# A change to a kernel

A Trainium2 kernel in Tile. Each change is traced through the code before it is run; then its result is given, and at the end why.

## The inputs

The reference program's inputs, by name, type and shape:

~~~text
x: float32 [16, 128, 256]
ctx_2048: float32 [16, 128, 256]
mask_BxS2_bk0: bool [16, 128]
L0_xattn_wq: float32 [256, 256]
L0_xattn_bq: float32 [256]
L0_xattn_wkv: float32 [512, 256]
L0_xattn_bkv: float32 [512]
L0_xattn_wp: float32 [256, 256]
L0_xattn_bp: float32 [256]
L0_ffn_attn_norm_w: float32 [256]
L0_ffn_q_w: float32 [2048, 256]
L0_ffn_k_w: float32 [512, 256]
L0_ffn_v_w: float32 [512, 256]
L0_ffn_o_w: float32 [256, 2048]
L0_ffn_q_norm_w: float32 [128]
L0_ffn_k_norm_w: float32 [128]
L0_ffn_ffn_norm_w: float32 [256]
L0_ffn_gate_w: float32 [8, 256]
L0_ffn_wg: float32 [8, 176, 256]
L0_ffn_wu: float32 [8, 176, 256]
L0_ffn_wd: float32 [8, 256, 176]
L1_ffn_w_gate: float32 [1024, 256]
L1_ffn_w_up: float32 [1024, 256]
L1_ffn_w_down: float32 [256, 1024]
L1_ffn_subln_weight: float32 [1024]
L2_xattn_q_w: float32 [256, 256]
L2_xattn_q_b: float32 [256]
L2_xattn_k_w: float32 [256, 256]
L2_xattn_k_b: float32 [256]
L2_xattn_v_w: float32 [256, 256]
L2_xattn_v_b: float32 [256]
L2_xattn_k_img_w: float32 [256, 256]
L2_xattn_k_img_b: float32 [256]
L2_xattn_v_img_w: float32 [256, 256]
L2_xattn_v_img_b: float32 [256]
L2_xattn_o_w: float32 [256, 256]
L2_xattn_o_b: float32 [256]
L2_xattn_norm_q_w: float32 [256]
L2_xattn_norm_k_w: float32 [256]
L2_xattn_norm_k_img_w: float32 [256]
L2_ffn_A: float32 [64, 16, 256]
L2_ffn_B: float32 [64, 256, 16]
L2_ffn_W: float32 [256, 256]
L2_ffn_bias: float32 [256]
L3_xattn_Wq: float32 [256, 256]
L3_xattn_bq: float32 [256]
L3_xattn_Wkv: float32 [256, 512]
L3_xattn_bkv: float32 [512]
L3_xattn_Wp: float32 [256, 256]
L3_xattn_bp: float32 [256]
L3_ffn_gate_w: float32 [8, 256]
L3_ffn_expert_gate: float32 [8, 176, 256]
L3_ffn_expert_up: float32 [8, 176, 256]
L3_ffn_expert_down: float32 [8, 256, 176]
L3_ffn_shared_gate: float32 [352, 256]
L3_ffn_shared_up: float32 [352, 256]
L3_ffn_shared_down: float32 [256, 352]
~~~

## The kernel

This version passes the check below. Parts that the changes do not touch are left out, as marked.

~~~python
from contextlib import contextmanager
import numpy as np
import concourse.bacc as bacc
import concourse.bass as bass
import concourse.tile as tile
from concourse import mybir
from concourse.bass_utils import run_bass_kernel_spmd
from concourse.masks import make_identity
F32 = mybir.dt.float32
BF16 = mybir.dt.bfloat16
F16 = mybir.dt.float16
I16 = mybir.dt.int16
# ... lines 13 to 16 left out
AX = mybir.AxisListType
PSUM = bass.MemoryType.PSUM
P = 128
NT = 16
D = 256
NH = 16
T = NT * P
# ... lines 24 to 26 left out
class Net:
# ... lines 28 to 31 left out
        self.ps = self.tag = None
        self.setup()
    def setup(self):
# ... lines 35 to 40 left out
        self.mhalf = c.tile([P, NH], F32, name="mhalf")
# ... lines 42 to 53 left out
        self.causal = c.tile([P, P], F32, name="causal")
        nc.gpsimd.memset(self.causal, 0.0)
        nc.gpsimd.affine_select(self.causal, self.causal, pattern=[[-1, P]], compare_op=ALU.is_ge,
                                fill=NEG, base=0, channel_multiplier=1)
        self.x = [c.tile([P, D], F32, name=f"x{t}", tag=f"x{t}") for t in range(NT)]
        self.ctxT = c.tile([P, 2, T], F32, name="ctxT")
    def load_x(self):
        for t in range(NT):
# ... lines 62 to 72 left out
    def rows(self, name, tag, cols=None):
        a = self.i[name]
        if cols is not None:
            a = a[cols]
        n = a.shape[0]
        t = self.w.tile([P, n], F32, name=f"r_{name}", tag=tag)
        self.nc.sync.dma_start(t, a.partition_broadcast(P))
        return t
    def cols(self, name, tag):
        n = self.i[name].shape[0] // P
        t = self.w.tile([P, n], F32, name=f"c_{name}", tag=tag)
        self.nc.sync.dma_start(t, self.i[name].rearrange("(c p) -> p c", p=P))
        return t
    @contextmanager
    def stream(self, name, bufs=2, small=3):
# ... lines 88 to 93 stand in the diff
    def s(self, n=1, name="sm", dtype=F32):
        return self.small.tile([P, n], dtype, name=name, tag=f"{name}{n}")
    @contextmanager
    def psum(self, **bufs):
        with self.tc.tile_pool(name="psum", bufs=1, space=PSUM) as self.ps:
            self.bufs = bufs
            yield
            self.ps = None
    def bank(self, shape, tag, name, dtype=F32):
        return self.ps.tile(shape, dtype, name=name, tag=tag, bufs=self.bufs[tag])
    def mm(self, shape, name="mm", dtype=F32):
        return self.bank(shape, self.tag or "mm", name, dtype)
    def tp(self, shape, name="tp", dtype=F32):
        return self.bank(shape, self.tag or ("tp" if "tp" in self.bufs else "mm"), name, dtype)
    def sc(self, shape, name="sc", dtype=F32):
        return self.bank(shape, "sc", name, dtype)
    def rpow(self, out, in_, scale, eps):
# ... lines 111 to 113 left out
        nc.gpsimd.tensor_scalar(v, in_, scale, eps, ALU.mult, ALU.add)
# ... lines 115 to 117 left out
        st = self.small.tile([P, 6], F32, name="ln_st", tag="ln_st")
        nc.vector.bn_stats(st, self.x[t])
        mv = self.small.tile([P, 2], F32, name="ln_mv", tag="ln_mv")
# ... lines 121 to 123 left out
        h = pool.tile([P, D], F32, name="ln_h", tag="ln_h")
        nc.vector.tensor_scalar(h, self.x[t], mv[:, 0:1], r, ALU.subtract, ALU.mult)
        return h
    def sumsq(self, in_, pool, n=D, junk=None):
# ... lines 128 to 130 left out
        self.nc.scalar.activation(junk, in_, AF.Square, accum_out=ss)
        return ss
    def transposed(self, src, n, pool, name, scale=None, shift=None, dtype=F32, tag=None, bufs=None):
        nc = self.nc
        out = pool.tile([P, n, P], dtype, name=name, tag=tag or name, **({"bufs": bufs} if bufs else {}))
        for j0 in range(0, n, 4):
            m = min(4, n - j0)
            ps = self.tp([P, m, P])
            for j in range(m):
                nc.tensor.transpose(ps[:, j, :], src[:, (j0 + j) * P:(j0 + j + 1) * P], self.ident)
            if scale is not None:
                for j in range(m):
                    nc.vector.tensor_scalar(out[:, j0 + j, :], ps[:, j, :],
                                            scale[:, j0 + j:j0 + j + 1], None, ALU.mult)
            elif shift is not None:
                nc.vector.tensor_scalar(out[:, j0:j0 + m, :], ps, shift, None, ALU.add)
            elif (j0 // 4) % 2 == 0:
                nc.scalar.copy(out[:, j0:j0 + m, :], ps)
            else:
                nc.vector.tensor_copy(out[:, j0:j0 + m, :], ps)
        return out
    def matmul_acc(self, ps, pairs):
        n = len(pairs)
        for j, (a, b) in enumerate(pairs):
            self.nc.tensor.matmul(ps, a, b, start=(j == 0), stop=(j == n - 1))
    def quant(self, src, n, pool, name, floor=1e-8):
        nc = self.nc
        am = self.s(1, "am")
        nc.vector.tensor_reduce(am, src, AX.X, ALU.max, apply_absolute_value=True)
        sc = self.s(1, "qs")
        nc.vector.tensor_scalar(sc, am, 1.0 / 127.0, floor, ALU.mult, ALU.max)
        r = self.s(1, "qr")
        nc.vector.reciprocal(r, sc)
        v = pool.tile([P, n], F32, name="qv", tag=f"qv{n}")
        nc.vector.tensor_scalar(v, src, r, MAGIC, ALU.mult, ALU.add)
# ... lines 166 to 172 stand in the diff
            nc.gpsimd.tensor_tensor(kx, kT[oc].unsqueeze(1).to_broadcast([P, 4, P]),
                                    self.hmask[:, hs].unsqueeze(2).to_broadcast([P, 4, P]), ALU.mult)
            ps = self.mm([P, 4, P], "scores")
            nc.tensor.matmul(ps, qT[:, oc, :], kx, start=True, stop=True)
            mx = self.s(4, "mx")
            nc.vector.tensor_reduce(mx, ps, AX.X, ALU.max)
# ... lines 179 to 184 stand in the diff
        rz = self.s(NH, "rz")
        nc.vector.reciprocal(rz, av[:, :, 16])
        o = pool.tile([P, NH, 16], F32, name="o", tag="o")
# ... lines 188 to 194 stand in the diff
        return v
    def quant_weight(self, name, pool, tag):
        nc = self.nc
        w = self.load(name, [P, 2, D], "x1", "(c p) i -> p c i", p=P)
        am = self.s(2, "wam")
        nc.vector.tensor_reduce(am, w, AX.X, ALU.max, apply_absolute_value=True)
        s = self.s(2, "ws")
        nc.vector.tensor_scalar(s, am, 1.0 / 127.0, 1e-8, ALU.mult, ALU.max)
        r = self.s(2, "wr")
        nc.vector.reciprocal(r, s)
        v = pool.tile([P, 2, D], F32, name="wv", tag="wv")
        wT = self.w.tile([P, 2, D], BF16, name=f"{name}T", tag=f"{tag}T")
        sb = self.w.tile([P, D], F32, name=f"{name}s", tag=f"{tag}s")
        bc = pool.tile([P, 2, P], F32, name="wbc", tag="wbc")
        ps = self.tp([P, 2, D], "wtp")
        pb = self.mm([P, D], "wsb")
        for oc in range(2):
            nc.vector.tensor_scalar(v[:, oc, :], w[:, oc, :], r[:, oc:oc + 1], MAGIC, ALU.mult, ALU.add)
            for ic in range(2):
                nc.tensor.transpose(ps[:, ic, oc * P:(oc + 1) * P], v[:, oc, ic * P:(ic + 1) * P], self.ident)
            nc.vector.tensor_scalar(bc[:, oc, :], self.ones, s[:, oc:oc + 1], None, ALU.mult)
            nc.tensor.matmul(pb[:, oc * P:(oc + 1) * P], bc[:, oc, :], self.ident, start=True, stop=True)
        nc.vector.tensor_scalar(wT, ps, -MAGIC, None, ALU.add)
        nc.vector.tensor_copy(sb, pb)
        return wT, sb
    def l0_xattn_weights(self):
        w = {}
        with self.tc.tile_pool(name="l0x_q", bufs=1) as pool:
            w["q"], w["sq"] = self.quant_weight("L0_xattn_wq", pool, "l0q")
            w["p"], w["sp"] = self.quant_weight("L0_xattn_wp", pool, "l0p")
        w["kv"] = self.load("L0_xattn_wkvT", [P, 2, 512], "x2", "(c p) o -> p c o", p=P)
        w["bq"], w["bp"] = self.rows("L0_xattn_bq", "b0"), self.rows("L0_xattn_bp", "b1")
        w["bv"] = self.rows("L0_xattn_bkv", "b2", slice(D, 2 * D))
        w["bk"] = self.cols("L0_xattn_bkv", "bc0")
        return w
    def l0_xattn(self, t, w, pool):
        nc = self.nc
        ctx = [self.ctxT[:, ic, t * P:(t + 1) * P] for ic in range(2)]
# ... lines 233 to 239 stand in the diff
        self.matmul_acc(ps, [(ctx[ic], w["kv"][:, ic, D:]) for ic in range(2)])
# ... lines 241 to 253 stand in the diff
        y = pool.tile([P, D], F32, name="y", tag="q")
        nc.vector.scalar_tensor_tensor(y, ps, so, w["sp"], ALU.mult, ALU.mult)
        nc.gpsimd.tensor_tensor(self.x[t], self.x[t], w["bp"], ALU.add)
        nc.gpsimd.tensor_tensor(self.x[t], self.x[t], y, ALU.add)
    def moe_weights(self, layer, ne):
        n, tail = divmod(ne * 176, P)
        wgu = self.load(f"{layer}_wgu", [P, 2, ne, 352], "mgu", "(c p) (e n) -> p c e n", p=P, n=352)
        wd = self.w.tile([P, n + (tail > 0), D], F32, name=f"w_{layer}_wd", tag="md")
        src = self.i[f"{layer}_wd"]
        self.nc.sync.dma_start(wd[:, :n, :], src[:n * P].rearrange("(c p) d -> p c d", p=P))
        if tail:
            self.nc.sync.dma_start(wd[:tail, n, :], src[n * P:])
        gate = self.load(f"{layer}_gateT", [P, 2, 8], "gate", "(c p) e -> p c e", p=P)
        return gate, wgu, wd
    def moe(self, hT, weights, ne, eps, pool, abufs=2):
# ... lines 269 to 272 left out
        ps = self.mm([P, 8], "logits")
        self.matmul_acc(ps, [(hT[:, ic, :], gate[:, ic, :]) for ic in range(2)])
        nm = self.s(1, "nm")
        nc.vector.tensor_reduce(nm, ps, AX.X, ALU.max, negate=True)
        p, z = self.s(8, "gp"), self.s(1, "gz")
        nc.scalar.activation(p, ps, AF.Exp, bias=nm, accum_out=z)
        rz = self.s(1, "grz")
        nc.vector.reciprocal(rz, z)
        nc.vector.tensor_scalar(p, p, rz, None, ALU.mult)
# ... lines 282 to 285 left out
        fidx = self.s(2, "gfidx")
        nc.vector.tensor_copy(fidx, idx[:, :2])
        den, w = self.s(1, "gden"), self.s(2, "gw")
        nc.vector.tensor_scalar(den, top[:, 0:1], top[:, 1:2], eps, ALU.add, ALU.add)
        nc.vector.reciprocal(den, den)
        nc.vector.tensor_scalar(w, top[:, :2], den, 0.5, ALU.mult, ALU.mult)
        comb, one = pool.tile([P, ne], F32, name="comb", tag="comb"), self.s(8, "gone")
        nc.vector.tensor_scalar(comb[:, :8], self.iota[:, :8], fidx[:, 0:1], w[:, 0:1], ALU.is_equal, ALU.mult)
        nc.vector.tensor_scalar(one, self.iota[:, :8], fidx[:, 1:2], w[:, 1:2], ALU.is_equal, ALU.mult)
        nc.vector.tensor_tensor(comb[:, :8], comb[:, :8], one, ALU.add)
        if ne > 8:
            nc.gpsimd.memset(comb[:, 8:], 0.5)
        n, tail = divmod(width, P)
        act = pool.tile([P, (n + (tail > 0)) * P], F32, name="act", tag="act", bufs=abufs)
# ... lines 300 to 305 stand in the diff
            nc.scalar.activation(a, gu[:, :inner], AF.Tanh, scale=0.5)
# ... lines 307 to 312 stand in the diff
        if tail:
            pairs.append((aT[:tail, n, :], wd[:tail, n, :]))
        self.matmul_acc(out, pairs)
        return out
    def l0_ffn_weights(self, pool):
        nc, w = self.nc, {}
        w["q"] = self.load("L0_ffn_qT", [P, 2, 2048], "wa", "(c p) n -> p c n", p=P)
        w["kv"] = self.load("L0_ffn_kvT", [P, 2, 1024], "wc", "(c p) n -> p c n", p=P)
        w["o"] = self.load("L0_ffn_oT", [P, 16, D], "wb", "(c p) n -> p c n", p=P)
        w["an"], w["fn"] = self.cols("L0_ffn_attn_norm_w", "bc1"), self.cols("L0_ffn_ffn_norm_w", "bc2")
        qn, kn = self.rows("L0_ffn_q_norm_w", "b3"), self.rows("L0_ffn_k_norm_w", "b4")
        cs = self.load("rope", [P, 2, 64], "rope", pool=pool)
        ct, st = (pool.tile([P, 2, P], F32, name=n, tag=n) for n in ("ct", "st"))
        for j, n in enumerate((qn, kn)):
# ... lines 327 to 332 left out
        w["moe"] = self.moe_weights("L0_ffn", 8)
        return w
    def rotated(self, ps, w, j, pool):
        nc = self.nc
        x = ps.rearrange("p (h d) -> p h d", d=P)
        rot = pool.tile([P, 4, P], F32, name="rot", tag="rot")
        nc.scalar.activation(rot, x, AF.Square)
        s, n = self.s(4, "s4"), self.s(4, "n4")
        nc.vector.tensor_reduce(s, rot, AX.X, ALU.add)
        self.rpow(n, s, 1.0 / P, 1e-6)
        r = pool.tile([P, 4, P], F32, name="r", tag="r")
        rot = pool.tile([P, 4, P], F32, name="rot", tag="rot")
        ct, st = (w[c][:, j, :].unsqueeze(1).to_broadcast([P, 4, P]) for c in ("ct", "st"))
        nc.vector.tensor_tensor(r, x, ct, ALU.mult)
        nc.vector.tensor_tensor(rot[:, :, :64], x[:, :, 64:], st[:, :, :64], ALU.mult)
# ... lines 348 to 354 stand in the diff
        ss, n = self.sumsq(h, pool, junk=hn), self.s(1, "n")
# ... lines 356 to 427 stand in the diff
        with tc.tile_pool(name="l1x_w", bufs=1) as wp, tc.tile_pool(name="l1x", bufs=2) as pool:
            mask = wp.tile([P, NT, P], U8, name="mask", tag="mask")
            nc.sync.dma_start(mask, self.i["mask"].partition_broadcast(P))
            for t in range(NT):
                ctx = self.load("ctx", [P, D], "ctx", pool=pool, src=self.i["ctx"][t])
                m = pool.tile([P, P], F32, name="m", tag="m")
                nc.gpsimd.tensor_copy(m, mask[:, t, :])
                valid = self.s(1, "valid")
                nc.vector.tensor_reduce(valid, m, AX.X, ALU.max)
                neg = pool.tile([P, P], F32, name="neg", tag="neg")
                nc.gpsimd.tensor_scalar(neg, m, -1.0, -NEG, ALU.add, ALU.mult)
                h = self.layernorm(t, pool)
                hT = self.transposed(h, 2, pool, "hT")
                ps = self.mm([P, P], "scores")
                self.matmul_acc(ps, [(hT[:, c, :], self.ctxT[:, c, t * P:(t + 1) * P]) for c in range(2)])
# ... lines 443 to 445 left out
                nm, z, rz = self.s(1, "nm"), self.s(1, "z"), self.s(1, "rz")
                nc.vector.tensor_reduce(nm, s, AX.X, ALU.max, negate=True)
                nc.scalar.activation(s, s, AF.Exp, bias=nm, accum_out=z)
                nc.vector.reciprocal(rz, z)
                nc.vector.tensor_tensor(rz, rz, valid, ALU.mult)
                pT = self.transposed(s, 1, pool, "pT")
                ps = self.mm([P, D], "read")
                nc.tensor.matmul(ps, pT[:, 0, :], ctx, start=True, stop=True)
                nc.vector.scalar_tensor_tensor(self.x[t], ps, rz, self.x[t], ALU.mult, ALU.add)
    def l1_ffn(self):
        nc, tc = self.nc, self.tc
        W = 1024
        subln = self.rows("L1_ffn_subln_weight", "b4k")
        with tc.tile_pool(name="l1f", bufs=2) as pool:
# ... lines 460 to 463 left out
            for j, w in enumerate(raw):
                nc.vector.tensor_reduce(sums[:, j:j + 1], w, AX.XY, ALU.add, apply_absolute_value=True)
            ps = self.mm([P, 3], "wtot")
# ... lines 467 to 470 left out
            nc.vector.reciprocal(r, mean)
            tern = []
            for j, w in enumerate(raw):
# ... lines 474 to 478 left out
                tern.append(q)
            wg, wu, wd = tern
            for t in range(NT):
                h = self.layernorm(t, pool)
                sx, hT = self.quant(h, D, pool, "hT", 1e-5 / 127.0)
                gate, up = self.sc([P, W], "gate"), self.sc([P, W], "up")
                for ps, w in ((gate, wg), (up, wu)):
                    for n in range(0, W, 512):
                        self.matmul_acc(ps[:, n:n + 512], [(hT[:, c, :], w[:, c, n:n + 512]) for c in range(2)])
                cg, cu = self.s(1, "cg"), self.s(1, "cu")
                nc.vector.tensor_scalar(cg, sx, mean[:, 0:1], None, ALU.mult)
                nc.vector.tensor_scalar(cu, sx, mean[:, 1:2], None, ALU.mult)
                relu = pool.tile([P, W], F32, name="relu", tag="relu")
                nc.scalar.activation(relu, gate, AF.Relu, scale=cg)
# ... lines 493 to 495 left out
                ss, n = self.sumsq(a, pool, W), self.s(1, "n")
                self.rpow(n, ss, 1.0 / W, 1e-6)
                nc.vector.scalar_tensor_tensor(a, a, n, subln, ALU.mult, ALU.mult)
                sa, aT = self.quant(a, W, pool, "aT", 1e-5 / 127.0)
                ps = self.mm([P, D], "down")
                self.matmul_acc(ps, [(aT[:, c, :], wd[:, c, :]) for c in range(8)])
                cd = self.s(1, "cd")
                nc.vector.tensor_scalar(cd, sa, mean[:, 2:3], None, ALU.mult)
                nc.vector.scalar_tensor_tensor(self.x[t], ps, cd, self.x[t], ALU.mult, ALU.add)
    def l2_xattn(self):
        nc, tc = self.nc, self.tc
        qw = self.load("L2_xattn_qT", [P, 2, D], "x1", "(c p) n -> p c n", p=P)
        kvw = self.load("L2_xattn_kvT", [P, 2, 2 * D], "x2", "(c p) n -> p c n", p=P)
        ow = self.load("L2_xattn_oT", [P, 2, D], "x3", "(c p) n -> p c n", p=P)
# ... lines 510 to 516 stand in the diff
                k = pool.tile([P, D], F32, name="k", tag="k")
                nc.vector.tensor_tensor(k, ps[:, :D], kb, ALU.add)
                ss, n = self.sumsq(k, pool), self.s(1, "n")
                self.rpow(n, ss, 1.0 / D, 1e-6)
                nc.gpsimd.tensor_scalar(k, k, n, None, ALU.mult)
                kT = self.transposed(k, 2, pool, "kT", scale=kn)
                h = self.layernorm(t, pool)
                hT = self.transposed(h, 2, pool, "hT")
                ps = self.mm([P, D], "q")
                self.matmul_acc(ps, [(hT[:, c, :], qw[:, c, :]) for c in range(2)])
                q = pool.tile([P, D], F32, name="q", tag="q")
                nc.vector.tensor_tensor(q, ps, qb, ALU.add)
                ss, qs = self.sumsq(q, pool), self.s(1, "qs")
# ... lines 530 to 541 stand in the diff
        aw = self.load("L2_ffn_AT", [P, 2, A * R], "wc", "(c p) n -> p c n", p=P)
        bw = self.load("L2_ffn_B", [P, 8, D], "md", "(c p) n -> p c n", p=P)
        ww = self.load("L2_ffn_WT", [P, 2, D], "x1", "(c p) n -> p c n", p=P)
        bias = self.rows("L2_ffn_bias", "b0")
        with tc.tile_pool(name="l2f", bufs=2) as pool:
            for t in range(NT):
                h = self.layernorm(t, pool)
                hT = self.transposed(h, 2, pool, "hT")
                vecs = self.sc([P, A, R], "vecs")
                flat = vecs.rearrange("p a r -> p (a r)")
                for n in range(0, A * R, 512):
                    self.matmul_acc(flat[:, n:n + 512], [(hT[:, c, :], aw[:, c, n:n + 512]) for c in range(2)])
                sq = pool.tile([P, A, R], F32, name="sq", tag="sq")
                nc.scalar.activation(sq, vecs, AF.Square)
                ss = pool.tile([P, A], F32, name="ss", tag="ss")
                nc.vector.tensor_reduce(ss, sq, AX.X, ALU.add)
# ... lines 558 to 565 left out
                rb = routes.unsqueeze(2).to_broadcast([P, A, R])
# ... lines 567 to 569 left out
                nc.vector.tensor_reduce(v, z.rearrange("p a r -> p r a"), AX.X, ALU.add)
                nc.vector.tensor_scalar(v, v, 1.0 / (K * K), None, ALU.mult)
                z = pool.tile([P, A, R], F32, name="z", tag="z")
                nc.gpsimd.tensor_tensor(z, rb, v.unsqueeze(1).to_broadcast([P, A, R]), ALU.mult)
                zT = self.transposed(z.rearrange("p a r -> p (a r)"), 8, pool, "zT")
                ps = self.mm([P, D], "out")
                self.matmul_acc(ps, [(hT[:, c, :], ww[:, c, :]) for c in range(2)]
                                + [(zT[:, c, :], bw[:, c, :]) for c in range(8)])
                nc.gpsimd.tensor_tensor(self.x[t], self.x[t], bias, ALU.add)
                nc.vector.tensor_tensor(self.x[t], ps, self.x[t], ALU.add)
    def quant_heads(self, src, pool):
        nc = self.nc
        v = src.rearrange("p (h d) -> p h d", d=16)
        am, sc, r = self.s(NH, "ham"), self.s(NH, "hs"), self.s(NH, "hr")
        nc.vector.tensor_reduce(am, v, AX.X, ALU.max, apply_absolute_value=True)
        nc.vector.tensor_scalar(sc, am, 1.0 / 127.0, 1e-8, ALU.mult, ALU.max)
        nc.vector.reciprocal(r, sc)
        nc.gpsimd.tensor_tensor(v, v, r.unsqueeze(2).to_broadcast([P, NH, 16]), ALU.mult)
        nc.gpsimd.tensor_scalar(src, src, MAGIC, None, ALU.add)
        return v, sc
    def transposed_heads(self, src, out):
        ps = self.tp([P, 8, P], "htp", BF16)
        for j in range(8):
            self.nc.tensor.transpose(ps[:, j, :], src[:, 2 * j:2 * j + 2, :].rearrange("p h d -> p (h d)"), self.identb)
        self.nc.scalar.copy(out, ps)
    def l3_kv(self):
# ... lines 596 to 604 left out
        v = self.w.tile([P, NT, D], BF16, name="v_int", tag="wc")
        sv = self.w.tile([P, 2], F32, name="sv", tag="sv")
        with tc.tile_pool(name="l3k", bufs=2) as pool, tc.tile_pool(name="l3v", bufs=1) as vp:
            for t in range(NT):
                ps = self.mm([P, D], "k")
# ... lines 610 to 614 left out
                nc.vector.tensor_tensor(kh, kh, sk.unsqueeze(2).to_broadcast([P, NH, 16]), ALU.mult)
                parts = pool.tile([P, NH, 64], BF16, name="parts", tag="parts")
# ... lines 617 to 624 left out
            for oc in range(2):
                for n in range(0, T, 512):
                    ps = self.mm([P, 512], "vT")
                    self.matmul_acc(ps, [(kvw[:, c, D + oc * P:D + (oc + 1) * P], self.ctxT[:, c, n:n + 512])
                                         for c in range(2)])
                    nc.scalar.activation(vT[:, oc, n:n + 512], ps, AF.Identity, bias=vb[:, 2 + oc:3 + oc])
            am, r = self.s(2, "vam"), self.s(2, "vr")
            nc.vector.tensor_reduce(am, vT, AX.X, ALU.max, apply_absolute_value=True)
            nc.vector.tensor_scalar(sv, am, 1.0 / 127.0, 1e-8, ALU.mult, ALU.max)
            nc.vector.reciprocal(r, sv)
            vi = vp.tile([P, 2, T], BF16, name="vi", tag="vi")
            for oc in range(2):
                nc.vector.tensor_scalar(vT[:, oc, :], vT[:, oc, :], r[:, oc:oc + 1], MAGIC, ALU.mult, ALU.add)
                nc.gpsimd.tensor_scalar(vi[:, oc, :], vT[:, oc, :], -MAGIC, None, ALU.add)
            for t in range(0, NT, 4):
                ps = self.tp([P, 4, D], "vtp", BF16)
                for j in range(4):
                    for oc in range(2):
                        nc.tensor.transpose(ps[:, j, oc * P:(oc + 1) * P],
                                            vi[:, oc, (t + j) * P:(t + j + 1) * P], self.identb)
                nc.scalar.copy(v[:, t:t + 4, :], ps)
        return qw, ow, qb, ob, kst, v, sv
    def l3_xattn(self, qw, ow, qb, ob, kst, v, sv):
        nc, tc = self.nc, self.tc
        LAG = 4
        E = mybir.EngineType
        with (tc.tile_pool(name="l3x", bufs=2) as pool, tc.tile_pool(name="l3p", bufs=3) as pp,
              tc.tile_pool(name="l3t", bufs=LAG + 1) as tp):
            st = {}
            def norm(t):
                s = self.small.tile([P, 6], F32, name="ln_st", tag="ln_st")
                nc.vector.bn_stats(s, self.x[t])
                mv = self.small.tile([P, 2], F32, name="ln_mv", tag="ln_mv")
# ... lines 658 to 664 left out
            def turn_h(t):
                st["hT"] = self.transposed(st["h"], 2, pool, "hT")
            def project_q(t):
                st["q"] = self.mm([P, D], "q")
                self.matmul_acc(st["q"], [(st["hT"][:, c, :], qw[:, c, :]) for c in range(2)])
            def bias_q(t):
# ... lines 671 to 674 left out
                am, s4, r, sq = self.s(NH, "ham"), self.s(NH, "hs4"), self.s(NH, "hr"), self.s(NH, "hs")
                nc.vector.tensor_reduce(am, v, AX.X, ALU.max, apply_absolute_value=True)
                nc.vector.tensor_scalar(s4, am, 1.0 / 127.0, 4e-8, ALU.mult, ALU.max)
                nc.vector.reciprocal(r, s4)
                nc.vector.tensor_scalar(sq, s4, 0.25, None, ALU.mult)
                nc.gpsimd.tensor_tensor(v, v, r.unsqueeze(2).to_broadcast([P, NH, 16]), ALU.mult)
                nc.gpsimd.tensor_scalar(q, q, MAGIC, None, ALU.add)
                qi = pool.tile([P, NH, 64], BF16, name="qi", tag="qi")
# ... lines 683 to 686 left out
            def turn_q(t):
                st["qT", t] = pool.tile([P, 8, P], BF16, name="qT", tag="qT")
                self.transposed_heads(st["qi"], st["qT", t])
            def divide(t):
                rz, z = self.s(NH, "rz"), st.pop(("z", t))
                nc.vector.tensor_reduce(rz, z, AX.X, ALU.add)
                nc.vector.reciprocal(rz, rz)
                nc.vector.tensor_scalar(rz, rz, 2.0 ** 24, None, ALU.mult)
                st["o"] = pool.tile([P, NH, 16], F32, name="o", tag="o")
                nc.vector.tensor_tensor(st["o"], st.pop(("av", t)), rz.unsqueeze(2).to_broadcast([P, NH, 16]), ALU.mult)
                nc.gpsimd.tensor_tensor(self.x[t], self.x[t], ob, ALU.add)
            def turn_o(t):
                ps = st["oTp"] = self.mm([P, 2, P], "oTp")
# ... lines 700 to 702 left out
            def scale_o(t):
                st["oT"] = pool.tile([P, 2, P], F32, name="oT", tag="oT")
                for c in range(2):
                    nc.vector.tensor_scalar(st["oT"][:, c, :], st["oTp"][:, c, :], sv[:, c:c + 1], None, ALU.mult)
            def project_o(t):
                st["out"] = self.mm([P, D], "out")
                self.matmul_acc(st["out"], [(st["oT"][:, c, :], ow[:, c, :]) for c in range(2)])
            def residual(t):
                nc.vector.tensor_tensor(self.x[t], st["out"], self.x[t], ALU.add)
            def scores(u, q):
                t, hd = divmod(u, NH)
                j, rows = hd // 2, slice(64 * (hd % 2), 64 * (hd % 2) + 64)
                ps = st["s", u, q] = self.bank([P, 512], "piece", "piece")
                nc.tensor.matmul(ps, st["qT", t][rows, j, :], kst[q // 2][rows, j, 512 * (q % 2):512 * (q % 2) + 512],
                                 start=True, stop=True)
            def peak(u, q):
                if q == 0:
                    st["nm", u] = self.s(4, "nm")
                nc.vector.tensor_reduce(st["nm", u][:, q:q + 1], st["s", u, q], AX.X, ALU.max, negate=True)
            def exponentials(u):
                t, hd = divmod(u, NH)
                if hd == 0:
                    st["z", t] = pool.tile([P, NH, 4], F32, name="z", tag="z")
                nb, sq = self.s(1, "nb"), st["sq", t][:, hd:hd + 1]
                nc.vector.tensor_reduce(nb, st.pop(("nm", u)), AX.X, ALU.min)
                nc.vector.tensor_scalar(nb, nb, sq, LN255, ALU.mult, ALU.add)
                p = pp.tile([P, T], I16, name="p", tag="p")
                for q in range(4):
                    nc.scalar.activation(p[:, 512 * q:512 * q + 512], st.pop(("s", u, q)), AF.Exp, bias=nb, scale=sq,
                                         accum_out=st["z", t][:, hd, q:q + 1])
                pT = st["pT", u] = tp.tile([P, NT, P], I16, name="pT", tag="pT")
                nc.sync.dma_start_transpose(pT, p)
            def values(u):
                t, hd = divmod(u, NH)
                if hd == 0:
                    st["av", t] = self.bank([P, NH, 16], "av", "av")
                pb = st.pop(("pT", u)).bitcast(F16)
                for c in range(NT):
                    nc.tensor.matmul(st["av", t][:, hd, :], pb[:, c, :], v[:, c, hd * 16:(hd + 1) * 16],
                                     start=(c == 0), stop=(c == NT - 1))
            next_tile = {0: norm, 1: norm_apply, 2: turn_h, 3: project_q, 4: bias_q, 10: turn_q}
            last_tile = {LAG: divide, LAG + 1: turn_o, LAG + 2: scale_o, LAG + 3: project_o, LAG + 4: residual}
            N = NT * NH
            with tc.manual_schedule(engines={E.PE, E.DVE, E.Activation, E.Pool, E.SP}):
                for f in next_tile.values():
                    f(0)
                for q in range(2):
                    scores(0, q)
                peak(0, 0)
                peak(0, 1)
                for u in range(N + NH):
                    t, hd = divmod(u, NH)
                    if u < N:
                        for q in (2, 3):
                            scores(u, q)
                            peak(u, q)
                        exponentials(u)
                    if 0 <= u - LAG < N:
                        values(u - LAG)
                    if u + 1 < N:
                        for q in range(2):
                            scores(u + 1, q)
                    if t + 1 < NT and hd in next_tile:
                        next_tile[hd](t + 1)
                    if t > 0 and hd in last_tile:
                        last_tile[hd](t - 1)
                    if u + 1 < N:
                        for q in range(2):
                            peak(u + 1, q)
    def l3_ffn(self):
# ... lines 773 to 784 stand in the diff
        self.load_x()
        if "l0" in layers:
            with self.tc.tile_pool(name="w0", bufs=1) as self.w:
                self.l0()
        with self.tc.tile_pool(name="w1", bufs=1) as self.w:
            self.rest([n for n in layers if n != "l0"])
        if layers[-1] != "l3_ffn":
            for t in range(NT):
                self.nc.sync.dma_start(self.out[t], self.x[t])
    def rest(self, layers):
        for name in layers:
            if name == "l3_ffn":
                self.l3_ffn()
            elif name == "l3_xattn":
                with self.psum(mm=2, tp=2, sc=2):
                    kv = self.l3_kv()
# ... lines 801 to 807 stand in the diff
        tc.tile_pool(name="const", bufs=1) as const,
        tc.tile_pool(name="small", bufs=3) as small,
    ):
        Net(tc, (const, small), ins, out).run(layers)
def layouts(a):
    f = {k: np.asarray(v) for k, v in a.items()}
    d = {"x": f["x"], "ctxT": f["ctx_2048"].reshape(T, D).T}
    for n in ("wq", "wp", "bq", "bp", "bkv"):
        d[f"L0_xattn_{n}"] = f[f"L0_xattn_{n}"]
    d["L0_xattn_wkvT"] = f["L0_xattn_wkv"].T
    freqs = 1.0 / np.float32(1e6) ** (np.arange(0, P, 2, dtype=np.float32) / np.float32(P))
    angle = np.outer(np.arange(P, dtype=np.float32), freqs)
    d["rope"] = np.stack([np.cos(angle), np.sin(angle)], axis=1)
    for n in ("attn_norm_w", "ffn_norm_w", "q_norm_w", "k_norm_w"):
# ... lines 822 to 850 left out
def kernel(layers=Net.LAYERS, **inputs):
# ... lines 852 to 857 left out
    out = nc.dram_tensor("out", (NT, P, D), F32, kind="ExternalOutput").ap()
# ... lines 859 to 862 left out
~~~

## The check

Each version is built for the chip and then run in the instruction-level simulator with its race detector on. The run must end, and the outputs must be finite and agree with the reference within bounds. A version can fail by a data race, a semaphore race, a deadlock, NaN or inf, wrong values, a read of memory that it has not written, or a refusal by the build. The simulator fills memory that was never written with NaN and refuses most reads of bytes that still belong to an earlier tile. Tile gives a tile its slot at its first write; tiles of one tag take their slots in the order in which the code first writes them, while other ready work may be reordered; a deadlock over slots is found when the kernel is built. The race detector takes semaphore waits and drains, with what follows from them, as order. Queue order serves between TensorE's matmuls and transposes, except in the row-tile case below; on another engine it does not order a compute instruction's write after an earlier compute instruction's read, whatever the distance. It also counts as data races, when nothing orders them, two engines on one PSUM bank and 32-partition quadrant, reads included; two matmuls from different row tiles of one tiling mode into one bank and quadrant; and two Pool instructions in which different Q7 cores both read or both write the same 16 partitions, the cores being counted from each operand's start partition. A wait on an engine's compute instruction covers its earlier compute instructions. Most reads of SBUF or PSUM bytes last written under another tensor's name are refused, padding included.

## Change 1, to the kernel above

~~~diff
--- before.py
+++ after.py
@@ -88,6 +88,22 @@
         with (self.tc.tile_pool(name=name, bufs=bufs) as pool,
               self.tc.tile_pool(name=f"{name}_s", bufs=small) as sm):
             yield pool, sm, name
+    def side_by_side(self, starts):
+        running, step = [], 0
+        while running or any(k >= step for k in starts):
+            running += [(st, make(self.enter(st))) for st, make in starts.get(step, ())]
+            still = []
+            for st, gen in running:
+                self.enter(st)
+                try:
+                    next(gen)
+                    still.append((st, gen))
+                except StopIteration:
+                    pass
+            running, step = still, step + 1
+    def run_all(self, gen):
+        for _ in gen:
+            pass
     def enter(self, stream):
         pool, self.small, self.tag = stream
         return pool
@@ -166,7 +182,7 @@
         return sc, self.transposed(v, n // P, pool, name, shift=-MAGIC, dtype=BF16)
     def attention(self, qT, kT, v, scale, pool):
         nc = self.nc
-        av = self.mm([P, NH, 17], "av")
+        av = self.bank([P, NH, 17], "av", "av")
         for g in range(4):
             oc, hs = g // 2, slice(4 * (g % 2), 4 * (g % 2) + 4)
             kx = pool.tile([P, 4, P], F32, name="kx", tag="kx", bufs=2)
@@ -179,6 +195,7 @@
             p = pool.tile([P, 4, P], F32, name="p", tag="p", bufs=2)
             nc.vector.tensor_tensor(p, ps, mx.unsqueeze(2).to_broadcast([P, 4, P]), ALU.subtract)
             nc.scalar.activation(p, p, AF.Exp, scale=scale)
+            yield
             pT = self.transposed(p.rearrange("p h k -> p (h k)"), 4, pool, "pT", bufs=2)
             for h in range(4):
                 nc.tensor.matmul(av[:, 4 * g + h, :], pT[:, h, :], v[:, 4 * g + h, :], start=True, stop=True)
@@ -188,7 +205,7 @@
         nc.vector.tensor_tensor(o, av[:, :, 0:16], rz.unsqueeze(2).to_broadcast([P, NH, 16]), ALU.mult)
         return o.rearrange("p h d -> p (h d)")
     def values(self, ps, bias, pool):
-        v = pool.tile([P, NH, 17], F32, name="v", tag="v")
+        v = pool.tile([P, NH, 17], F32, name="v", tag="v", bufs=2)
         self.nc.gpsimd.memset(v[:, :, 16:17], 1.0)
         self.nc.vector.tensor_tensor(v[:, :, 0:16], ps.rearrange("p (h d) -> p h d", d=16),
                                      bias.rearrange("p (h d) -> p h d", d=16), ALU.add)
@@ -233,7 +250,7 @@
         ps = self.mm([P, 2, P], "kT")
         for oc in range(2):
             self.matmul_acc(ps[:, oc, :], [(w["kv"][:, ic, oc * P:(oc + 1) * P], ctx[ic]) for ic in range(2)])
-        kT = pool.tile([P, 2, P], F32, name="kT", tag="kT")
+        kT = pool.tile([P, 2, P], F32, name="kT", tag="kT", bufs=2)
         for oc in range(2):
             nc.scalar.activation(kT[:, oc, :], ps[:, oc, :], AF.Identity, bias=w["bk"][:, oc:oc + 1])
         ps = self.mm([P, D])
@@ -241,13 +258,15 @@
         v = self.values(ps, w["bv"], pool)
         h = self.layernorm(t, pool)
         sx, hT = self.quant(h, D, pool, "hT")
+        yield
         ps = self.mm([P, D])
         self.matmul_acc(ps, [(hT[:, ic, :], w["q"][:, ic, :]) for ic in range(2)])
         q = pool.tile([P, D], F32, name="q", tag="q")
         nc.vector.scalar_tensor_tensor(q, ps, sx, w["sq"], ALU.mult, ALU.mult)
         nc.gpsimd.tensor_tensor(q, q, w["bq"], ALU.add)
         qT = self.transposed(q, 2, pool, "qT")
-        o = self.attention(qT, [kT[:, oc, :] for oc in range(2)], v, 0.25, pool)
+        yield
+        o = yield from self.attention(qT, [kT[:, oc, :] for oc in range(2)], v, 0.25, pool)
         so, oT = self.quant(o, D, pool, "oT")
         ps = self.mm([P, D])
         self.matmul_acc(ps, [(oT[:, ic, :], w["p"][:, ic, :]) for ic in range(2)])
@@ -300,6 +319,8 @@
         if tail:
             nc.gpsimd.memset(act[:, width:], 0.0)
         for e in range(ne):
+            if e % 2 == 0:
+                yield
             gu = self.mm([P, 2 * inner], "gu")
             self.matmul_acc(gu, [(hT[:, ic, :], wgu[:, ic, e, :]) for ic in range(2)])
             a = pool.tile([P, inner], F32, name="ma", tag="ma")
@@ -307,6 +328,7 @@
             nc.vector.scalar_tensor_tensor(a, a, 1.0, gu[:, :inner], ALU.add, ALU.mult)
             nc.vector.scalar_tensor_tensor(act[:, e * inner:(e + 1) * inner], a, comb[:, e:e + 1], gu[:, inner:],
                                            ALU.mult, ALU.mult)
+        yield
         aT = self.transposed(act, n + (tail > 0), pool, "actT", bufs=abufs)
         out = self.mm([P, D], "moe")
         pairs = [(aT[:, c, :], wd[:, c, :]) for c in range(n)]
@@ -348,7 +370,7 @@
         nc.vector.tensor_tensor(rot[:, :, 64:], x[:, :, :64], st[:, :, 64:], ALU.mult)
         nc.gpsimd.tensor_tensor(r, r, rot, ALU.add)
         return r, n
-    def l0_attention(self, t, w, pool):
+    def l0_keys(self, t, w, tiles, pool):
         nc = self.nc
         h = self.layernorm(t, pool)
         hn = pool.tile([P, D], F32, name="hn", tag="hn")
@@ -356,72 +378,83 @@
         self.rpow(n, ss, 1.0 / D, 1e-6)
         nc.vector.tensor_scalar(hn, h, n, None, ALU.mult)
         hT = self.transposed(hn, 2, pool, "hT", scale=w["an"])
-        ps = self.mm([P, 512], "k")
+        yield
+        ps = self.bank([P, 512], "aq", "k")
         self.matmul_acc(ps, [(hT[:, c, :], w["kv"][:, c, :512]) for c in range(2)])
         r, n = self.rotated(ps, w, 1, pool)
         nc.gpsimd.tensor_tensor(r, r, n.unsqueeze(2).to_broadcast([P, 4, P]), ALU.mult)
-        kT = self.transposed(r.rearrange("p h d -> p (h d)"), 4, pool, "kT")
-        ps = self.mm([P, 512], "v")
+        ps = self.bank([P, 512], "aq", "v")
         self.matmul_acc(ps, [(hT[:, c, :], w["kv"][:, c, 512:]) for c in range(2)])
         v = pool.tile([P, 512], F32, name="v", tag="v")
         nc.scalar.copy(v, ps)
-        proj = self.mm([P, D], "oproj")
-        for g in range(4):
-            ps = self.mm([P, 512], "q")
-            self.matmul_acc(ps, [(hT[:, c, :], w["q"][:, c, g * 512:(g + 1) * 512]) for c in range(2)])
-            r, n = self.rotated(ps, w, 0, pool)
-            qT = self.transposed(r.rearrange("p h d -> p (h d)"), 4, pool, "qT")
-            qs, nb, z = self.s(4, "qs"), self.s(4, "nb"), self.s(4, "z")
-            nc.gpsimd.tensor_scalar(qs, n, P ** -0.5, None, ALU.mult)
-            ps = self.mm([P, 4, P], "scores")
-            for j in range(4):
-                nc.tensor.matmul(ps[:, j, :], qT[:, j, :], kT[:, g, :], start=True, stop=True)
-            s = pool.tile([P, 4, P], F32, name="s", tag="s")
-            nc.vector.tensor_tensor(s, ps, self.causal.unsqueeze(1).to_broadcast([P, 4, P]), ALU.add)
-            nc.vector.tensor_reduce(nb, s, AX.X, ALU.max, negate=True)
-            nc.vector.tensor_tensor(nb, nb, qs, ALU.mult)
-            for j in range(4):
-                nc.scalar.activation(s[:, j, :], s[:, j, :], AF.Exp, bias=nb[:, j:j + 1],
-                                     scale=qs[:, j:j + 1], accum_out=z[:, j:j + 1])
-            rz = self.s(4, "rz")
-            nc.vector.reciprocal(rz, z)
-            nc.gpsimd.tensor_tensor(s, s, rz.unsqueeze(2).to_broadcast([P, 4, P]), ALU.mult)
-            pT = self.transposed(s.rearrange("p h k -> p (h k)"), 4, pool, "pT")
-            ps = self.mm([P, 4, P], "oT")
-            nc.tensor.matmul(ps, v[:, g * P:(g + 1) * P], pT, start=True, stop=True)
-            oT = pool.tile([P, 4, P], F32, name="oT", tag="oT")
-            nc.scalar.copy(oT, ps)
-            for j in range(4):
-                c = 4 * g + j
-                nc.tensor.matmul(proj, oT[:, j, :], w["o"][:, c, :], start=(c == 0), stop=(c == 15))
-        hid = pool.tile([P, D], F32, name="hid", tag="hid")
-        nc.vector.tensor_tensor(hid, proj, h, ALU.add)
-        nc.gpsimd.tensor_tensor(self.x[t], self.x[t], hid, ALU.add)
-        return hid
-    def l0_moe(self, t, hid, w, pool):
-        nc = self.nc
+        yield
+        kT = self.transposed(r.rearrange("p h d -> p (h d)"), 4, pool, "kT")
+        tiles[t] = h, hT, kT, v
+    def l0_group(self, t, g, w, tiles, pool):
+        nc = self.nc
+        h, hT, kT, v = tiles[t]
+        ps = self.bank([P, 512], "aq", "q")
+        self.matmul_acc(ps, [(hT[:, c, :], w["q"][:, c, g * 512:(g + 1) * 512]) for c in range(2)])
+        r, n = self.rotated(ps, w, 0, pool)
+        qs, nb, z, rz = self.s(4, "qs"), self.s(4, "nb"), self.s(4, "z"), self.s(4, "rz")
+        nc.gpsimd.tensor_scalar(qs, n, P ** -0.5, None, ALU.mult)
+        qT = self.transposed(r.rearrange("p h d -> p (h d)"), 4, pool, "qT")
+        yield
+        ps = self.bank([P, 4, P], "as", "scores")
+        for j in range(4):
+            nc.tensor.matmul(ps[:, j, :], qT[:, j, :], kT[:, g, :], start=True, stop=True)
+        s = pool.tile([P, 4, P], F32, name="s", tag="s")
+        nc.vector.tensor_tensor(s, ps, self.causal.unsqueeze(1).to_broadcast([P, 4, P]), ALU.add)
+        nc.vector.tensor_reduce(nb, s, AX.X, ALU.max, negate=True)
+        nc.vector.tensor_tensor(nb, nb, qs, ALU.mult)
+        for j in range(4):
+            nc.scalar.activation(s[:, j, :], s[:, j, :], AF.Exp, bias=nb[:, j:j + 1],
+                                 scale=qs[:, j:j + 1], accum_out=z[:, j:j + 1])
+        nc.vector.reciprocal(rz, z)
+        nc.gpsimd.tensor_tensor(s, s, rz.unsqueeze(2).to_broadcast([P, 4, P]), ALU.mult)
+        yield
+        pT = self.transposed(s.rearrange("p h k -> p (h k)"), 4, pool, "pT")
+        ps = self.mm([P, 4, P], "oT")
+        nc.tensor.matmul(ps, v[:, g * P:(g + 1) * P], pT, start=True, stop=True)
+        oT = pool.tile([P, 4, P], F32, name="oT", tag="oT", bufs=1)
+        nc.scalar.copy(oT, ps)
+        if g == 0:
+            tiles["proj"] = self.bank([P, D], "ap", "oproj")
+        proj = tiles["proj"]
+        for j in range(4):
+            c = 4 * g + j
+            nc.tensor.matmul(proj, oT[:, j, :], w["o"][:, c, :], start=(c == 0), stop=(c == 15))
+        if g == 3:
+            hid = tiles["hid", t] = pool.tile([P, D], F32, name="hid", tag="hid")
+            nc.vector.tensor_tensor(hid, proj, h, ALU.add)
+            nc.gpsimd.tensor_tensor(self.x[t], self.x[t], hid, ALU.add)
+    def l0_moe(self, t, w, tiles, pool):
+        nc = self.nc
+        hid = tiles["hid", t]
         hn = pool.tile([P, D], F32, name="hn", tag="hn")
         ss, n = self.sumsq(hid, pool, junk=hn), self.s(1, "n")
         self.rpow(n, ss, 1.0 / D, 1e-6)
         nc.vector.tensor_scalar(hn, hid, n, None, ALU.mult)
         hT = self.transposed(hn, 2, pool, "hT", scale=w["fn"])
-        out = self.moe(hT, w["moe"], 8, 1e-9, pool, 1)
+        out = yield from self.moe(hT, w["moe"], 8, 1e-9, pool, 1)
         nc.vector.tensor_tensor(self.x[t], out, self.x[t], ALU.add)
     @contextmanager
     def l0_weights(self, pool):
         self.tag = "x"
         yield self.l0_xattn_weights(), self.l0_ffn_weights(pool)
     def l0(self):
-        with self.tc.tile_pool(name="l0w", bufs=1) as wp, self.psum(x=2, a=4, m=2), self.l0_weights(wp) as (wx, wf), (
+        with self.tc.tile_pool(name="l0w", bufs=1) as wp, self.psum(x=1, av=1, aq=1, a=1, **{"as": 1}, ap=1, m=2), self.l0_weights(wp) as (wx, wf), (
                 self.stream("x", bufs=1, small=2)) as sx, self.stream("a") as sa, self.stream("m", small=2) as sm:
-            hid = {}
-            for t in range(NT + 2):
-                if t >= 2:
-                    self.l0_moe(t - 2, hid.pop(t - 2), wf, self.enter(sm))
-                if 1 <= t <= NT:
-                    hid[t - 1] = self.l0_attention(t - 1, wf, self.enter(sa))
-                if t < NT:
-                    self.l0_xattn(t, wx, self.enter(sx))
+            tiles = {}
+            starts = {}
+            for t in range(NT):
+                starts.setdefault(4 * t, []).append((sx, lambda p, t=t: self.l0_xattn(t, wx, p)))
+                starts.setdefault(4 * t + 8, []).append((sa, lambda p, t=t: self.l0_keys(t, wf, tiles, p)))
+                for g in range(4):
+                    starts.setdefault(4 * t + 11 + g, []).append(
+                        (sa, lambda p, t=t, g=g: self.l0_group(t, g, wf, tiles, p)))
+                starts.setdefault(4 * t + 17, []).append((sm, lambda p, t=t: self.l0_moe(t, wf, tiles, p)))
+            self.side_by_side(starts)
         self.tag, self.small = None, self.small0
     def l1_xattn(self):
         nc, tc = self.nc, self.tc
@@ -510,7 +543,7 @@
         qb, kb, vb, ob = (self.rows(f"L2_xattn_{n}_b", f"b{j}") for j, n in enumerate(("q", "k_img", "v_img", "o")))
         qn, kn = self.cols("L2_xattn_norm_q_w", "bc0"), self.cols("L2_xattn_norm_k_img_w", "bc1")
         with tc.tile_pool(name="l2x", bufs=2) as pool:
-            for t in range(NT):
+            def tile(t):
                 ps = self.mm([P, 2 * D], "kv")
                 self.matmul_acc(ps, [(self.ctxT[:, c, t * P:(t + 1) * P], kvw[:, c, :]) for c in range(2)])
                 v = self.values(ps[:, D:], vb, pool)
@@ -530,12 +563,14 @@
                 self.rpow(qs, ss, 1.0 / D, 1e-6)
                 nc.gpsimd.tensor_scalar(qs, qs, 0.25, None, ALU.mult)
                 qT = self.transposed(q, 2, pool, "qT", scale=qn)
-                o = self.attention(qT, [kT[:, c, :] for c in range(2)], v, qs, pool)
+                o = yield from self.attention(qT, [kT[:, c, :] for c in range(2)], v, qs, pool)
                 oT = self.transposed(o, 2, pool, "oT")
                 ps = self.mm([P, D], "out")
                 self.matmul_acc(ps, [(oT[:, c, :], ow[:, c, :]) for c in range(2)])
                 nc.gpsimd.tensor_tensor(self.x[t], self.x[t], ob, ALU.add)
                 nc.vector.tensor_tensor(self.x[t], ps, self.x[t], ALU.add)
+            for t in range(NT):
+                self.run_all(tile(t))
     def l2_ffn(self):
         nc, tc = self.nc, self.tc
         A, R, K = 64, 16, 4
@@ -773,12 +808,13 @@
         moe_w = self.moe_weights("L3_ffn", 10)
         with self.psum(m=8), self.stream("m") as st:
             pool = self.enter(st)
-            for t in range(NT):
+            def tile(t):
                 h = self.layernorm(t, pool)
                 hT = self.transposed(h, 2, pool, "hT")
-                out = self.moe(hT, moe_w, 10, 1e-20, pool)
+                out = yield from self.moe(hT, moe_w, 10, 1e-20, pool)
                 self.nc.vector.tensor_tensor(self.x[t], out, self.x[t], ALU.add)
                 self.nc.sync.dma_start(self.out[t], self.x[t])
+            self.side_by_side({5 * t: [(st, lambda p, t=t: tile(t))] for t in range(NT)})
         self.tag, self.small = None, self.small0
     LAYERS = ("l0", "l1_xattn", "l1_ffn", "l2_xattn", "l2_ffn", "l3_xattn", "l3_ffn")
     def run(self, layers):
@@ -801,7 +837,7 @@
                 with self.psum(mm=1, av=1, piece=6):
                     self.l3_xattn(*kv)
             else:
-                with self.psum(mm=2, tp=2, sc=2):
+                with self.psum(mm=2, tp=2, **({"av": 1, "sc": 1} if name == "l2_xattn" else {"sc": 2})):
                     getattr(self, name)()
 def build(tc, ins, out, layers=Net.LAYERS):
     with (
~~~

### Trace

1. The hunks in order.
   - `side_by_side` and `run_all` are added. They drive generators, and `side_by_side` calls `enter` before each `next`.
   - `attention` moves `av` to its own PSUM tag and yields after each Exp.
   - `values` and the `kT` of `l0_xattn` get `bufs=2`. `l0_xattn` gains yields.
   - `moe` yields at even `e` and before `aT`.
   - `l0_attention` becomes `l0_keys` plus `l0_group`, with tags `aq`, `as`, `ap` and `a`, and `oT` at `bufs=1`. `l0_moe` reads `tiles["hid", t]`.
   - `l0` has new PSUM counts and a start table.
   - `l2_xattn` wraps its body in a generator. `l3_ffn` starts a tile every 5 steps. `rest` gives `l2_xattn` the counts `av` 1 and `sc` 1.

2. Driver. New generators are appended to `running`, so older ones run first in each step. Each advance is preceded by `self.enter(st)`, which resets `self.small` and `self.tag`. The lambdas bind `t=t, g=g`. The loop goes on while `running` is non-empty or a start key lies at or beyond `step`, so the last tiles drain. `attention` and `moe` are now generators; their printed callers use `yield from`, and `l2_xattn` is driven by `run_all`. No printed caller receives a bare generator as a value.

3. PSUM count. `x=1, av=1, aq=1, a=1, as=1, ap=1, m=2` is 8 banks. The largest tile, `[P, 4, P]` F32, is 2048 bytes, one bank; `av` is 16*17*4 = 1088 bytes. In `l2_xattn`, mm 2 + tp 2 + av 1 is 5, and `sc` at 1 stays within 8 even if used at two banks. It fits.

4. Can `x=1` deadlock in `quant_weight`, where `self.tag = "x"`? `ps = self.tp(...)` and `pb = self.mm(...)` share the one slot. `ps` is first written by the transposes of oc=0. The first write of `pb`, the oc=0 matmul, then needs the slot back, while the last reader of `ps` is `nc.vector.tensor_scalar(wT, ps, -MAGIC, None, ALU.add)` after the loop. That reader needs the oc=1 transposes, which need `v[:, 1, :]`, made by DVE from `w` and `r`. None of these reads `pb`. The `bc` halves are disjoint and also independent of `pb`. So the oc=1 transposes and `wT` can go ahead while the `pb` matmuls are held; then the slot is freed, both `pb` matmuls run, and `sb` reads them. First writes within a tag keep code order (`ps`, `pb`, `ps`, `pb`), and this sequence keeps it. There is no cycle, provided ready work passes a held instruction, which the stated rule allows.

5. Stream x, bufs 1, small 2. `l0_xattn(t)` runs in steps 4t to 4t+6: projections and `hT`; `q` and `qT`; scores g0; then pT g and scores g+1; at 4t+5 pT g2 and scores g3; at 4t+6 pT g3, `o`, and `y`.
   - Tile t+1 starts at 4t+4. `hT` there follows the last read of hT(t) at 4t+1.
   - `kT` and `v` of t are still read at 4t+5 and 4t+6, and two slots hold both tiles. Tile t+2 writes at 4t+8.
   - qT(t+1) is written in step 4t+5, after scores g3 of t in the same step because t is older.
   - y(t), tag `q`, comes at 4t+6, after q(t+1) was read into qT at 4t+5.
   - `qs`: qs(t+1,h) lives 4t+4 to 4t+5; qs(t,o) lives inside 4t+6. Two slots suffice.
   - av(t) is first written at 4t+3 and read at 4t+6; av(t+1) starts at 4t+7.
   
   Only `av` crosses a yield in PSUM, so the single `x` bank never has a later tile written ahead of an earlier reader here.

6. Stream a, bufs 2, small 3. Keys run at 4t+8 to 4t+10; group g runs at 4t+11+g to 4t+13+g. `tiles[t]` is set at 4t+10, before group 0.
   - `ln_h`: h(t) is last read at 4t+16 by `hid`; h(t+2) is written at 4t+16, by a generator appended later. It follows in code.
   - hT(t) is last read at 4t+14, kT(t) at 4t+15, v(t) at 4t+16. Their t+2 writers come at 4t+16, 4t+18 and 4t+17.
   - `r` is the narrow one, since the keys' `r` crosses a yield. At step 4t+9 come r of keys, then r of g2 of t-1. At 4t+10, keys read r (`kT = self.transposed(...)`), and only later in that step does g3 write a third r. The list order g1, keys, g2, g3 gives that, since keys was appended at 4t+8. Closed.
   - `qs4` spans two steps, with one new tile a step; three slots hold it.
   - `aq` with one bank: the Square and multiplications on `k` precede `v` in code, and each `q` is consumed in its stage.

7. Is the accumulation in `proj` disturbed? It opens with `start=(c == 0)` at 4t+13 and closes at c=15 in 4t+16, alone in tag `ap`. The Trainium skill's PSUM page says `first_mm` clears bits over the bank and quadrants written; no other tile shares this bank. proj(t+1) is opened at 4t+17, after `hid` read it. `tiles["proj"]` is replaced only then.

8. Stream m. l0: `moe(t)` runs 4t+17 to 4t+22 with five yields; `hid` was set at 4t+16. `act` has one slot. Width is 8*176 = 1408 = 11*128, tail 0, so there is no early memset; act(t+1) is first written at 4t+22, after `aT` of t in that step. `hT` and `comb` overlap by one tile, with two slots. hid(t) is read at 4t+17, long before hid(t+2).
   For l3, 1760 = 13*128 + 96, so the memset of act(t+1) falls at 5t+5 while act(t) is read at 5t+6. `abufs` defaults to 2, and act(t+2) starts at 5t+10. The last 32 columns are written by that memset, so `aT` reads nothing unwritten.

9. Values and data order. x[t] is updated by xattn at 4t+6, read by keys at 4t+8, updated at 4t+16 and by moe at 4t+22, in the order of the old code. `rz` and `z` are written before use. In `l0_keys`, `r` is scaled by `n` before the yield; the late transpose sees the scaled tile. The inner `tile` functions hide only the imported module `tile`, which the printed code of `l2_xattn` and `l3_ffn` does not use; `pool.tile` is an attribute.

10. Space. `kT` adds 1024 bytes and `v` 1088 in stream x; `oT` at one slot returns 2048. The growth is 64 bytes, so a refusal is unlikely, though the total cannot be formed.

11. Weighing. Apart from step 4, in the overlapping streams every new tile is first written after the last access of the tile whose slot it takes, so program order itself is a valid schedule there. The riskiest new access is the `pb` matmul held behind `ps` in the one `x` bank; the independence of the `wT` line from `pb` closes it. The forecast is that the version passes, with a slot deadlock as the remaining risk.

Verdict before the run: it passes the check (chance of passing: 85 in 100).

### Result

The version passed the check. It also gave the right result on a Trainium2 chip.

## Why change 1 passed

A near version deadlocked:

~~~text
DeadlockException: Deadlock detected!
Tile v_355 (needed by I-356, InstMemset from kernel.py::209) is waiting for a slot of tag 'v' (without tag= or offset=, a tile's tag is its name) of pool 'x' (bufs=1); all of that tag's slots are held by v_257.
Tile ln_h_823 (needed by I-824, InstTensorScalarPtr from kernel.py::141) is waiting for a slot of tag 'ln_h' (without tag= or offset=, a tile's tag is its name) of pool 'x' (bufs=1); all of that tag's slots are held by ln_h_543.
[cut]
~~~

From that version to this one:

~~~diff
--- before.py
+++ after.py
@@ -206,5 +206,5 @@
         return o.rearrange("p h d -> p (h d)")
     def values(self, ps, bias, pool):
-        v = pool.tile([P, NH, 17], F32, name="v", tag="v")
+        v = pool.tile([P, NH, 17], F32, name="v", tag="v", bufs=2)
         self.nc.gpsimd.memset(v[:, :, 16:17], 1.0)
         self.nc.vector.tensor_tensor(v[:, :, 0:16], ps.rearrange("p (h d) -> p h d", d=16),
@@ -251,5 +251,5 @@
         for oc in range(2):
             self.matmul_acc(ps[:, oc, :], [(w["kv"][:, ic, oc * P:(oc + 1) * P], ctx[ic]) for ic in range(2)])
-        kT = pool.tile([P, 2, P], F32, name="kT", tag="kT")
+        kT = pool.tile([P, 2, P], F32, name="kT", tag="kT", bufs=2)
         for oc in range(2):
             nc.scalar.activation(kT[:, oc, :], ps[:, oc, :], AF.Identity, bias=w["bk"][:, oc:oc + 1])
@@ -417,5 +417,5 @@
         ps = self.mm([P, 4, P], "oT")
         nc.tensor.matmul(ps, v[:, g * P:(g + 1) * P], pT, start=True, stop=True)
-        oT = pool.tile([P, 4, P], F32, name="oT", tag="oT")
+        oT = pool.tile([P, 4, P], F32, name="oT", tag="oT", bufs=1)
         nc.scalar.copy(oT, ps)
         if g == 0:
~~~

The place nearest to breaking is the one-slot stream `x`, where two tiles of `l0_xattn` overlap. `l0_xattn(t)` runs in steps 4t to 4t+6 and tile t+1 starts at 4t+4. There `values` first writes a new `v` with its `memset`, while the old `v` is still to be read by `nc.tensor.matmul(av[:, 4 * g + h, :], pT[:, h, :], v[:, 4 * g + h, :], ...)` at 4t+5 and 4t+6. `kT` of tile t is likewise still read, by `kx` for g=3 at 4t+5. With `bufs=2` on both, tile t+1 has its own slot, and tile t+2 comes only at 4t+8.

The near version lacked those two settings. Its message names the pair for `v`: `v_355`, needed by an `InstMemset`, waits on tag `v` of pool `x` (bufs=1), held by `v_257`. The `ln_h` line is likely a consequence: the tile ahead cannot advance. That `kT` alone would also have blocked is not run. Read from the code, the cycle closes through the one `x` bank: the `ps` that `values` of tile t+1 reads keeps the bank until `v` can be written, while the `pT` transposes of tile t for g=2, later in code order in that tag, must run before the old `v` has had its last read. So a tile first written in the code before the last read of an earlier tile of its tag needs a further slot when that read cannot go ahead without it; `ps` and `pb` of step 4 share one slot and pass, because the last read of `ps` does not need `pb`. The `oT` setting gives a slot back and is likely about space.

The trace in hindsight. Step 5 decided it: it sets `kT` and `v` at two slots against the reads at 4t+5 and 4t+6, which the near message confirms for `v`. In step 8 the l0 `moe(t)` span "4t+17 to 4t+22 with five yields" recounts right: four even `e` and one before `aT`. Its "`hT` and `comb` overlap by one tile" holds only for the steps: at 4t+21 tile t reads both before tile t+1 writes its own, so the second slot is spare there and the conclusion stands. Step 11 says, of the overlapping streams, "every new tile is first written after the last access of the tile whose slot it takes", apart from step 4; step 4's `pb` is indeed an exception, and the pass settles that doubt. Step 10 left the total unformed; the build settles it.

To carry over. When a loop body becomes overlapping generators in a pool with `bufs=1`, list each tile that is still read after the next tile's code first writes its tag, and check that the tag has a second slot or that those reads can go ahead without the waiting write.
